# A change to a kernel

A Trainium2 kernel in raw Bass. Each change is traced through the code before it is run; then its result is given, and at the end why.

## The inputs

From the reference program:

~~~python
kernel_name = 'mk_xattn_ffn_d1_seqx_r8_4ef74f'
~~~

The reference program's inputs, by name, type and shape:

~~~text
x: float32 [32, 128, 128]
ctx_1024: float32 [32, 128, 128]
mask_BxS2_bf1: bool [32, 128]
L0_xattn_Wq: float32 [128, 128]
L0_xattn_Wkv: float32 [256, 128]
L0_xattn_Wc: float32 [128, 128]
L0_ffn_router_w: float32 [8, 128]
L0_ffn_w1: float32 [8, 512, 128]
L0_ffn_b1: float32 [8, 512]
L0_ffn_w2: float32 [8, 128, 512]
L0_ffn_b2: float32 [8, 128]
~~~

## The kernel

This version passes the check below. Parts that the changes do not touch are left out, as marked.

~~~python
from contextlib import ExitStack
import concourse.bass as bass
from concourse import mybir
F32 = mybir.dt.float32
BF16 = mybir.dt.bfloat16
U8 = mybir.dt.uint8
ALU = mybir.AluOpType
ACT = mybir.ActivationFunctionType
AX = mybir.AxisListType
P = 128
BATCH, SEQ, D = 32, 128, 128
HEADS = 16
HD = D // HEADS
PAIRS = HEADS // 2
GB = 4
GROUPS = BATCH // GB
GT = GB * SEQ
GH = GB * HEADS
EPS = 1e-5
EXPERTS, FF = 8, 512
FC = FF // P
HALF = P // 2
SLOT = 2 * HD
SIDE_ROW = 6 * SLOT
SHIFT_ROW = SIDE_ROW + 3
ROWS = SIDE_ROW + 6
Q_PARTS = (0, 0, 1, 1, 0, 2)
K_PARTS = (0, 1, 0, 1, 2, 0)
UNITS = HEADS // 4
# ... lines 30 to 36 stand in the diff
    for _ in range(3):
        bits = np.array(rest, np.float32).view(np.uint32)
        top = np.array((int(bits) & 0xFFFF0000), np.uint32).view(np.float32)
        parts.append(float(top))
        rest = np.float32(rest - top)
    return parts
def xattn_ffn(nc, x, ctx_t, mask, mask_t, wq_t, wkv_t, wc_t, router_t, w1_t, b1_t, w2_t, b2, out):
    stack = ExitStack()
    with stack:
        def sb(name, shape, dt=F32):
            return stack.enter_context(nc.sbuf_tensor(name, shape, dt))
        def ps(name, shape, dt=F32):
            return stack.enter_context(nc.psum_tensor(name, shape, dt))
        def sem(name):
            return stack.enter_context(nc.semaphore(name))
        xs = sb("xs", [P, BATCH, D])
        mask_rows8 = sb("mask_rows8", [GROUPS, GT], U8)
        mask_rows = sb("mask_rows", [GROUPS, GT], BF16)
        key_terms = sb("key_terms", [GROUPS, 6, GT], BF16)
        query_terms = sb("query_terms", [GROUPS, 6, GT], BF16)
        mask_cols8 = sb("mask_cols8", [P, BATCH], U8)
        mask_cols = sb("mask_cols", [P, BATCH])
        wq_sb = sb("wq_sb", [P, D])
        wkv_sb = sb("wkv_sb", [P, 2 * D])
# ... lines 61 to 68 stand in the diff
        var_eps = sb("var_eps", [P, GB])
        minus_half = sb("minus_half", [P, GB])
        zero = sb("zero", [P, 1])
        rstd = sb("rstd", [P, GB])
        qscale = sb("qscale", [P, GB])
        xq = sb("xq", [P, GB, D])
        xq_t = sb("xq_t", [P, GT])
        q32 = sb("q32", [P, GT])
        k32 = sb("k32", [P, GT])
        qpart = [sb(f"qpart{i}", [P, GT], BF16) for i in range(3)]
# ... lines 79 to 93 stand in the diff
        w1_sb = sb("w1_sb", [P, EXPERTS, FF])
        w2_sb = sb("w2_sb", [P, EXPERTS, FC, D])
        b1_sb = sb("b1_sb", [P, EXPERTS, FC])
        b2_sb = sb("b2_sb", [EXPERTS, D])
        iota_i = sb("iota_i", [P, EXPERTS], mybir.dt.int32)
        iota8 = sb("iota8", [P, EXPERTS])
        logits = sb("logits", [P, GB, EXPERTS])
        chosen = [sb(f"chosen{i}", [P, GB, EXPERTS]) for i in range(2)]
        tmp8 = sb("tmp8", [P, GB, EXPERTS])
        masked = sb("masked", [P, GB, EXPERTS])
        top = [sb(f"top{i}", [P, GB]) for i in range(2)]
        index = sb("index", [P, GB])
        gap = sb("gap", [P, GB])
        ratio = sb("ratio", [P, GB])
# ... lines 108 to 120 stand in the diff
        x_loaded = sem("x_loaded")
# ... lines 122 to 130 stand in the diff
        values_set = sem("values_set")
        mask_prep = sem("mask_prep")
        ln_stats = sem("ln_stats")
        ln_moments = sem("ln_moments")
        ln_var = sem("ln_var")
        ln_rstd = sem("ln_rstd")
        ln_scale = sem("ln_scale")
        xq_ready = sem("xq_ready")
        xqt_done = sem("xqt_done")
        xqt_copied = sem("xqt_copied")
        q_done = sem("q_done")
        q_copied = sem("q_copied")
        k_done = sem("k_done")
        k_masked = sem("k_masked")
        v_done = sem("v_done")
        v_copied = sem("v_copied")
        q_split = sem("q_split")
        k_split = sem("k_split")
        smax_done = sem("smax_done")
        max_taken = sem("max_taken")
        shift_split = sem("shift_split")
        shift_turned = sem("shift_turned")
        shift_copied = sem("shift_copied")
# ... lines 154 to 159 stand in the diff
        yt_copied = sem("yt_copied")
        proj_done = sem("proj_done")
        resid_done = sem("resid_done")
        out_stored = sem("out_stored")
        router_steps = sem("router_steps")
        ratio_done = sem("ratio_done")
        logits_done = sem("logits_done")
        gate_done = sem("gate_done")
        gate_copied = sem("gate_copied")
        bias_done = sem("bias_done")
        hidden_done = sem("hidden_done")
        gelu_done = sem("gelu_done")
        expert_done = sem("expert_done")
        expert_added = sem("expert_added")
        ffn_loaded = sem("ffn_loaded")
# ... lines 175 to 181 stand in the diff
        @block.sync
        def _(sp):
            sp.dma_start(mask_rows8[:], mask).then_inc(masks_loaded, 16)
            sp.dma_start(mask_cols8[:], mask_t).then_inc(masks_loaded, 16)
            sp.dma_start(xs[:, 0:GB, :], x[:, 0:GB, :]).then_inc(x_loaded, 16)
            sp.dma_start(xs[:, GB:, :], x[:, GB:, :]).then_inc(x_loaded, 16)
            sp.dma_start(wq_sb[:], wq_t).then_inc(weights_loaded, 16)
            sp.dma_start(wkv_sb[:], wkv_t).then_inc(weights_loaded, 16)
            sp.dma_start(wc_sb[:], wc_t).then_inc(weights_loaded, 16)
            for dst, src in ((router_sb, router_t), (w1_sb, w1_t), (w2_sb, w2_t), (b1_sb, b1_t), (b2_sb, b2)):
                sp.dma_start(dst[:], src).then_inc(ffn_loaded, 16)
            sp.wait_ge(mask_prep, 10)
            sp.dma_start(key_terms_d, key_terms[:]).then_inc(terms_stored, 16)
            sp.dma_start(query_terms_d, query_terms[:]).then_inc(terms_stored, 16)
            sp.dma_start(mask_d, mask_rows[:]).then_inc(terms_stored, 16)
            sp.wait_ge(terms_stored, 48)
# ... lines 198 to 246 stand in the diff
        @block.gpsimd
        def _(pool):
            nc.gpsimd.memset(ident[:], 0.0).then_inc(ident_zero, 1)
            nc.gpsimd.memset(ident_b[:], 0.0).then_inc(ident_zero, 1)
            pool.wait_ge(ident_zero, 2)
            for m in (ident, ident_b):
                nc.gpsimd.affine_select(out=m[:], in_=m[:], compare_op=ALU.not_equal, fill=1.0, base=0,
                                        pattern=[[-1, P]], channel_multiplier=1).then_inc(ident_made, 1)
            nc.gpsimd.iota(iota_i[:], [[1, EXPERTS]], base=EXPERTS, channel_multiplier=0).then_inc(ident_made, 1)
# ... lines 256 to 262 stand in the diff
                pool.wait_ge(src_ready, g + 1)
                nc.gpsimd.tensor_tensor(parts[0][:], src[:], no_shift, ALU.add).then_inc(step, 1)
                pool.wait_ge(step, 4 * g + 1)
                nc.gpsimd.tensor_tensor(rest[:], src[:], parts[0][:], ALU.subtract).then_inc(step, 1)
                pool.wait_ge(step, 4 * g + 2)
# ... lines 268 to 285 stand in the diff
        @block.scalar
        def _(act):
            def copy_xqt(g, first=False):
                act.wait_ge(xqt_done, g + 1)
                if not first:
                    act.wait_ge(q_done, g)
                nc.scalar.activation(xq_t[:], prep[:], ACT.Copy).then_inc(xqt_copied, 1)
            def copy_q(g, first=False):
                act.wait_ge(q_done, g + 1)
                if not first:
                    act.wait_ge(q_split, 4 * g)
                nc.scalar.activation(q32[:], prep[:], ACT.Copy).then_inc(q_copied, 1)
# ... lines 298 to 313 stand in the diff
                    act.wait_ge(attn_done, n - 1 + CREDIT)
                w = HEADS * SEQ // 2
                nc.scalar.activation(probs[np_][:, u * w:(u + 1) * w],
                                     sexp[u][:].rearrange("p i h q -> p (i h q)"), ACT.Exp).then_inc(exp_done, 1)
            def copy_yt(n, first):
                act.wait_ge(yt_done, n + 1 + CREDIT)
# ... lines 320 to 355 stand in the diff
                copy_xqt(g + GROUPS, True)
                act.wait_ge(router_steps, ROUTER_STEPS * g + 10)
                nc.scalar.activation(ratio[:], gap[:], ACT.Exp).then_inc(ratio_done, 1)
                act.wait_ge(gate_done, g + 1)
                nc.scalar.activation(gate_t[:], prep[0:EXPERTS, :], ACT.Copy).then_inc(gate_copied, 1)
                for e in range(EXPERTS):
                    for c in range(FC):
                        m = FC * e + c
                        act.wait_ge(hidden_done, EXPERTS * FC * g + m + 1)
                        if e >= 2:
                            act.wait_ge(expert_done, EXPERTS * g + e - 1)
                        nc.scalar.activation(hidden[e % 2][:, c, :], hidden_ps[m % 4], ACT.Gelu,
                                             bias=b1_sb[:, e, c:c + 1]).then_inc(gelu_done, 1)
        @block.tensor
        def _(pe):
            def turn_xq(g):
                pe.wait_ge(xq_ready, GB * (g + 1))
                for b in range(GB):
                    last = nc.tensor.transpose(prep[:, b * SEQ:(b + 1) * SEQ], xq[:, b, :], ident[:])
                last.then_inc(xqt_done, 1)
            def project_q(g):
# ... lines 377 to 393 stand in the diff
                    pe.wait_ge(max_taken, 4 * UNITS * g + j - 1)
                ks = slice(b * SEQ, (b + 1) * SEQ)
                for i in range(2):
                    for hp in range(2):
                        last = nc.tensor.matmul(smax[j % 2][:, i, hp, :], qstack[gp][0:ROWS, 2 * u + i, hp, ks],
                                                kstack[gp][0:ROWS, 2 * u + i, ks], start=True, stop=True)
                last.then_inc(smax_done, 1)
            def scores_for_exp(n, b, gp, u, free):
                if free:
                    pe.wait_ge(exp_done, 2 * n + u - 1)
                ks = slice(b * SEQ, (b + 1) * SEQ)
                for i in range(4):
                    last = nc.tensor.matmul(sexp[u][:, i, :, :], kstack[gp][0:ROWS, 4 * u + i, ks],
                                            qstack[gp][0:ROWS, 4 * u + i, :, ks], start=True, stop=True)
                last.then_inc(sexp_done, 1)
            def attend(n, b, gp, first):
                pe.wait_ge(exp_done, 2 * n + 2)
# ... lines 411 to 426 stand in the diff
            for g in range(2):
                if g:
                    pe.wait_ge(q_copied, g)
                project_k(g, g)
                pe.wait_ge(k_masked, g + 1)
                turn_xq(g)
                project_q(g)
            pe.wait_ge(q_copied, 2)
            project_v(0, 0)
            stacks_ready(pe, 0, 0)
# ... lines 437 to 489 stand in the diff
            with pe.Fori(0, GROUPS) as g:
                turn_xq(g + GROUPS)
                pe.wait_ge(xqt_copied, g + GROUPS + 1)
                for b in range(GB):
                    last = nc.tensor.matmul(tail[:, b * EXPERTS:(b + 1) * EXPERTS], xq_t[:, b * SEQ:(b + 1) * SEQ],
                                            router_sb[:], start=True, stop=True)
                last.then_inc(logits_done, 1)
                def up(e):
                    for c in range(FC):
                        m = FC * e + c
                        if m >= 4:
                            pe.wait_ge(gelu_done, EXPERTS * FC * g + m - 3)
                        nc.tensor.matmul(hidden_ps[m % 4], w1_sb[:, e, c * P:(c + 1) * P], xq_t[:],
                                         start=True, stop=True).then_inc(hidden_done, 1)
                def down(e):
                    pe.wait_ge(gelu_done, EXPERTS * FC * g + FC * (e + 1))
                    if e >= 2:
                        pe.wait_ge(expert_added, (EXPERTS + 1) * GB * g + GB * e)
                    for b in range(GB):
                        for c in range(FC):
                            last = nc.tensor.matmul(expert_ps[e % 2][:, b, :], hidden[e % 2][:, c, b * SEQ:(b + 1) * SEQ],
                                                    w2_sb[:, e, c, :], start=(c == 0), stop=(c == FC - 1))
                    last.then_inc(expert_done, 1)
                up(0)
                pe.wait_ge(router_steps, ROUTER_STEPS * (g + 1) + 1)
                for b in range(GB):
                    last = nc.tensor.transpose(prep[0:EXPERTS, b * SEQ:(b + 1) * SEQ], gate[:, b, :], ident[:])
                last.then_inc(gate_done, 1)
                pe.wait_ge(gate_copied, g + 1)
                for b in range(GB):
                    last = nc.tensor.matmul(tail[:, b * D:(b + 1) * D], gate_t[:, b * SEQ:(b + 1) * SEQ], b2_sb[:],
                                            start=True, stop=True)
                last.then_inc(bias_done, 1)
# ... lines 523 to 527 left out
        def _(dve):
            steps = [0]
            def step(ins):
                steps[0] += 1
                ins.then_inc(mask_prep, 1)
            dve.sem_inc(resid_done, CREDIT)
            dve.wait_ge(masks_loaded, 32)
            step(nc.vector.tensor_copy(mask_rows[:], mask_rows8[:]))
            step(nc.vector.tensor_scalar(mask_cols[:], mask_cols8[:], float(HD) ** -0.5, None, ALU.mult))
# ... lines 537 to 543 stand in the diff
                step(nc.vector.tensor_copy(query_terms[:, s, :], mask_rows[:]))
            def layernorm_stats(g, done=0):
                for b in range(GB):
                    nc.vector.bn_stats(stats[:, b, :], xs[:, GB * g + b, :]).then_inc(ln_stats, 1)
                dve.wait_ge(ln_stats, GB * (g + done + 1))
                mean_sum, mean_diff, moment_sum, diff_sq = (ln_tmp[:, i, :] for i in range(4))
                nc.vector.tensor_tensor(mean_sum, stats[:, :, 1], stats[:, :, 4], ALU.add).then_inc(ln_moments, 1)
                nc.vector.tensor_tensor(mean_diff, stats[:, :, 1], stats[:, :, 4], ALU.subtract).then_inc(ln_moments, 1)
# ... lines 552 to 559 left out
            def layernorm_apply(g, first=False, done=0):
                dve.wait_ge(ln_rstd, g + done + 1)
                if done:
                    nc.vector.tensor_copy(qscale[:], rstd[:]).then_inc(ln_scale, 1)
                else:
                    nc.vector.tensor_tensor(qscale[:], rstd[:], mask_cols[:, bass.ds(GB * g, GB)], ALU.mult).then_inc(ln_scale, 1)
                dve.wait_ge(ln_scale, g + done + 1)
                if not first:
                    dve.wait_ge(xqt_done, g + done)
                for b in range(GB):
                    nc.vector.tensor_scalar(xq[:, b, :], xs[:, GB * g + b, :], mean[:, b:b + 1], qscale[:, b:b + 1],
# ... lines 571 to 604 stand in the diff
                dve.wait_ge(proj_done, n + 1 + CREDIT)
                nc.vector.tensor_tensor(xs[:, n, :], xs[:, n, :], tail[:, 0:D], ALU.add).then_inc(resid_done, 1)
            dve.wait_ge(x_loaded, 32)
            for g in range(2):
# ... lines 609 to 636 stand in the diff
            nc.vector.tensor_copy(iota8[:], iota_i[:]).then_inc(router_steps, 1)
            with dve.Fori(0, GROUPS) as g:
                dve.wait_ge(resid_done, BATCH + CREDIT)
                layernorm_stats(g, GROUPS)
                layernorm_apply(g, False, GROUPS)
                count = [0]
                def did(ins, wait=True):
# ... lines 644 to 651 left out
                did(nc.vector.tensor_copy(logits[:], tail[:, 0:GB * EXPERTS].rearrange("p (b e) -> p b e", b=GB)))
                for k, src in enumerate((logits, masked)):
                    did(nc.vector.tensor_reduce(top[k][:], src[:], AX.X, ALU.max))
                    if k:
                        did(nc.vector.tensor_tensor(gap[:], top[1][:], top[0][:], ALU.subtract))
                    did(nc.vector.tensor_tensor(tmp8[:], src[:], wide(top[k]), ALU.is_equal))
# ... lines 658 to 667 left out
                did(nc.vector.reciprocal(share[0][:], index[:]))
# ... lines 669 to 674 left out
                for b in range(GB):
                    nc.vector.tensor_tensor(xs[:, GB * g + b, :], xs[:, GB * g + b, :], tail[:, b * D:(b + 1) * D],
# ... lines 677 to 684 left out
def kernel(x, ctx_1024, mask_BxS2_bf1, L0_xattn_Wq, L0_xattn_Wkv, L0_xattn_Wc, L0_ffn_router_w, L0_ffn_w1, L0_ffn_b1,
# ... lines 686 to 692 left out
    def pair_columns(w_t):
        return w_t.reshape(D, PAIRS, 2, HD).transpose(0, 2, 3, 1).reshape(D, D)
    x, ctx = np.asarray(x), np.asarray(ctx_1024)
    mask = np.asarray(mask_BxS2_bf1).view(np.uint8)
    wkv_t = np.asarray(L0_xattn_Wkv).T
    arrays = {
        "x": lay(x.transpose(1, 0, 2)),
        "ctx_t": lay(ctx.transpose(2, 0, 1).reshape(D, BATCH * SEQ)),
        "mask": lay(mask.reshape(GROUPS, GT)),
# ... lines 702 to 707 left out
        "b1_t": lay(np.asarray(L0_ffn_b1).reshape(EXPERTS, FC, P).transpose(2, 0, 1)),
        "w2_t": lay(np.asarray(L0_ffn_w2).reshape(EXPERTS, D, FC, P).transpose(3, 0, 2, 1)),
# ... lines 710 to 714 left out
    out = nc.dram_tensor("out_dram", (SEQ, BATCH, D), mb.dt.float32, kind="ExternalOutput").ap()
# ... lines 716 to 718 left out
~~~

## The check

Each version is built for the chip and then run in the instruction-level simulator with its race detector on. The run must end, and the outputs must be finite and agree with the reference within bounds. A version can fail by a data race, a semaphore race, a deadlock, NaN or inf, wrong values, a read of memory that it has not written, or a refusal by the build. The simulator fills memory that was never written with NaN and refuses most reads of bytes that still belong to an earlier tile. The race detector takes semaphore waits and drains, with what follows from them, as order. Queue order serves between TensorE's matmuls and transposes, except in the row-tile case below; on another engine it does not order a compute instruction's write after an earlier compute instruction's read, whatever the distance. It also counts as data races, when nothing orders them, two engines on one PSUM bank and 32-partition quadrant, reads included; two matmuls from different row tiles of one tiling mode into one bank and quadrant; and two Pool instructions in which different Q7 cores both read or both write the same 16 partitions, the cores being counted from each operand's start partition. A wait on an engine's compute instruction covers its earlier compute instructions. Most reads of SBUF or PSUM bytes last written under another tensor's name are refused, padding included.

## Change 1, to the kernel above

~~~diff
--- before.py
+++ after.py
@@ -30,7 +30,9 @@
 UW = 4 * SEQ
 ROUTER_STEPS = 19
 CREDIT = 1
-S1_SPREAD = (6, 5, 5, 0)
+RING = 3
+LOOPED = 6
+HEADROOM = 32
 def bf16_parts(value):
     import numpy as np
     rest, parts = np.float32(value), []
@@ -61,8 +63,8 @@
         wc_sb = sb("wc_sb", [P, D])
         ident = sb("ident", [P, P])
         ident_b = sb("ident_b", [P, P], BF16)
-        ctx_sb = [sb(f"ctx{i}", [P, GT]) for i in range(2)]
-        kmask = [sb(f"kmask{i}", [P, GT], BF16) for i in range(2)]
+        ctx_sb = [sb(f"ctx{i}", [P, GT]) for i in range(RING)]
+        kmask = [sb(f"kmask{i}", [P, GT], BF16) for i in range(RING)]
         stats = sb("stats", [P, GB, 6])
         mean = sb("mean", [P, GB])
         ln_tmp = sb("ln_tmp", [P, 4, GB])
@@ -79,15 +81,16 @@
         kpart = [sb(f"kpart{i}", [P, GT], BF16) for i in range(3)]
         qrest = sb("qrest", [P, GT])
         krest = sb("krest", [P, GT])
-        qstack = [sb(f"qstack{i}", [P, PAIRS, 2, GT], BF16) for i in range(2)]
-        kstack = [sb(f"kstack{i}", [P, PAIRS, GT], BF16) for i in range(2)]
-        negmax = sb("negmax", [P, PAIRS, 2, GB])
-        shift = sb("shift", [P, 3, GH], BF16)
-        shift_rest = sb("shift_rest", [P, GH])
-        shift_t = sb("shift_t", [P, 2, SEQ], BF16)
+        qstack = [sb(f"qstack{i}", [P, PAIRS, 2, GT], BF16) for i in range(RING)]
+        kstack = [sb(f"kstack{i}", [P, PAIRS, GT], BF16) for i in range(RING)]
+        negmax = sb("negmax", [P, PAIRS, 2])
+        shift = [sb(f"shift{i}", [P, 3, HEADS], BF16) for i in range(2)]
+        shift_rest = sb("shift_rest", [P, HEADS])
+        shift_t = [sb(f"shift_t{i}", [3 * HEADS, SEQ], BF16) for i in range(2)]
         probs = [sb(f"probs{i}", [P, HEADS * SEQ]) for i in range(2)]
-        values = [sb(f"values{i}", [P, GB, HEADS, HD + 1]) for i in range(2)]
+        values = [sb(f"values{i}", [P, GB, HEADS, HEADROOM]) for i in range(RING)]
         denom = sb("denom", [P, HEADS])
+        attn_t = sb("attn_t", [P, HEADS // 4, SEQ])
         y = sb("y", [P, HEADS, HD])
         y_t = sb("y_t", [P, SEQ])
         router_sb = sb("router_sb", [P, EXPERTS])
@@ -108,13 +111,14 @@
         share = [sb(f"share{i}", [P, GB]) for i in range(2)]
         gate = sb("gate", [P, GB, EXPERTS])
         gate_t = sb("gate_t", [EXPERTS, GT])
-        hidden = [sb(f"hidden{i}", [P, FC, GT]) for i in range(2)]
+        hidden = [probs[i][:].rearrange("p (c t) -> p c t", c=FC) for i in range(2)]
         smax = [ps(f"smax{i}", [P, 2, 2, SEQ]) for i in range(2)]
         sexp = [ps(f"sexp{i}", [P, 4, 2, SEQ]) for i in range(2)]
         prep = ps("prep", [P, GT])
         tail = ps("tail", [P, GT])
         shift_ps = prep[:].bitcast(BF16)
-        attn_ps = tail[:, 0:HEADS * (HD + 1)].rearrange("p (h c) -> p h c", c=HD + 1)
+        attn_ps = tail[:].rearrange("p (h q) -> p h q", q=SEQ)
+        heads_ps = tail[:].rearrange("p (h c) -> p h c", c=HEADROOM)
         key_terms_d = nc.dram_tensor("key_terms_d", [GROUPS, 6, GT], BF16, kind="Internal").ap()
         query_terms_d = nc.dram_tensor("query_terms_d", [GROUPS, 6, GT], BF16, kind="Internal").ap()
         mask_d = nc.dram_tensor("mask_d", [GROUPS, GT], BF16, kind="Internal").ap()
@@ -122,9 +126,9 @@
         weights_loaded = sem("weights_loaded")
         masks_loaded = sem("masks_loaded")
         terms_stored = sem("terms_stored")
-        ctx_loaded = [sem(f"ctx_loaded{i}") for i in range(2)]
-        stacks_loaded = [sem(f"stacks_loaded{i}") for i in range(2)]
-        shift_loaded = sem("shift_loaded")
+        ctx_loaded = [sem(f"ctx_loaded{i}") for i in range(RING)]
+        stacks_loaded = [sem(f"stacks_loaded{i}") for i in range(RING)]
+        shift_loaded = [sem(f"shift_loaded{i}") for i in range(2)]
         ident_zero = sem("ident_zero")
         ident_made = sem("ident_made")
         cleared = sem("cleared")
@@ -154,6 +158,8 @@
         sexp_done = sem("sexp_done")
         exp_done = sem("exp_done")
         attn_done = sem("attn_done")
+        attn_copied = sem("attn_copied")
+        heads_done = sem("heads_done")
         denom_done = sem("denom_done")
         y_ready = sem("y_ready")
         yt_done = sem("yt_done")
@@ -175,7 +181,9 @@
         STACK_DMAS = len(K_PARTS) + 2 * len(Q_PARTS) + 2
         neg = bf16_parts(-1e9)
         def stacks_ready(eng, g, gp):
-            eng.wait_ge(stacks_loaded[gp], 16 * STACK_DMAS * ((g - gp) // 2 + 1))
+            eng.wait_ge(stacks_loaded[gp], 16 * STACK_DMAS * ((g - gp) // RING + 1))
+        def ctx_ready(eng, g, gp):
+            eng.wait_ge(ctx_loaded[gp], 32 * ((g - gp) // RING + 1))
         hidden_ps = [sexp[i][:].rearrange("p i h q -> p (i h q)")[:, k * GT:(k + 1) * GT] for i in range(2) for k in range(2)]
         expert_ps = [smax[i][:].rearrange("p i h q -> p (i h) q") for i in range(2)]
         block = stack.enter_context(nc.Block())
@@ -198,49 +206,60 @@
             def load_ctx(g, gp):
                 sp.dma_start(ctx_sb[gp][:], ctx_t[:, bass.ds(g * GT, GT)]).then_inc(ctx_loaded[gp], 16)
                 sp.dma_start(kmask[gp][:], mask_d[bass.ds(g, 1), :].to_broadcast([P, GT])).then_inc(ctx_loaded[gp], 16)
-            def stack_keys(gp):
-                for slot, part in enumerate(K_PARTS):
-                    rows = kstack[gp][SLOT * slot:SLOT * (slot + 1)]
-                    sp.dma_start(rows, kpart[part][:]).then_inc(stacks_loaded[gp], 16)
-            def stack_queries(gp):
-                for slot, part in enumerate(Q_PARTS):
-                    for hp in range(2):
-                        row = SLOT * slot + HD * hp
-                        sp.dma_start(qstack[gp][row:row + HD, :, hp, :],
-                                     qpart[part][HALF * hp:HALF * (hp + 1), :]).then_inc(stacks_loaded[gp], 16)
-            def load_stacks(g, gp, reuse):
-                if reuse:
-                    sp.wait_ge(sexp_done, 8 * (g - 1))
+            def stack_part(gp, part, step, g):
+                sp.wait_ge(k_split if step == "k" else q_split, 4 * g + (1, 3, 4)[part])
+                for slot in range(len(K_PARTS)):
+                    if step == "k" and K_PARTS[slot] == part:
+                        sp.dma_start(kstack[gp][SLOT * slot:SLOT * (slot + 1)], kpart[part][:]).then_inc(stacks_loaded[gp], 16)
+                    if step == "q" and Q_PARTS[slot] == part:
+                        for hp in range(2):
+                            row = SLOT * slot + HD * hp
+                            sp.dma_start(qstack[gp][row:row + HD, :, hp, :],
+                                         qpart[part][HALF * hp:HALF * (hp + 1), :]).then_inc(stacks_loaded[gp], 16)
+            def load_terms(g, gp):
                 for tile, terms, copies in ((kstack[gp], key_terms_d, PAIRS), (qstack[gp], query_terms_d, HEADS)):
                     src = terms[bass.ds(g, 1), :, :].rearrange("g s t -> (g s) t").rearrange("s (o t) -> s o t", o=1)
                     sp.dma_start(tile[SIDE_ROW:ROWS], src.to_broadcast([6, copies, GT])).then_inc(stacks_loaded[gp], 16)
-                sp.wait_ge(k_split, 4 * (g + 1))
-                stack_keys(gp)
-                sp.wait_ge(q_split, 4 * (g + 1))
-                stack_queries(gp)
-            def load_shift(g, gp):
-                sp.wait_ge(shift_copied, 2 * (g + 1))
-                rows = qstack[gp][SHIFT_ROW:ROWS].rearrange("s i h t -> s (i h t)")
-                sp.dma_start(rows[0:2, :], shift_t[:, 0, :]).then_inc(shift_loaded, 16)
-                sp.dma_start(rows[2:3, :], shift_t[0:GH, 1, :]).then_inc(shift_loaded, 16)
+            def load_shift(n, g, gp, b):
+                sp.wait_ge(shift_copied, n + 1)
+                rows = qstack[gp][SHIFT_ROW:ROWS].rearrange("s i h t -> s (i h) t")
+                sp.dma_start(rows[:, :, b * SEQ:(b + 1) * SEQ], shift_t[b % 2][:]).then_inc(shift_loaded[b % 2], 16)
             load_ctx(0, 0)
             load_ctx(1, 1)
-            sp.wait_ge(cleared, 2)
-            load_stacks(0, 0, False)
-            load_stacks(1, 1, False)
-            load_shift(0, 0)
+            sp.wait_ge(cleared, RING)
+            for g in range(2):
+                load_terms(g, g)
+                for side in "kq":
+                    for part in range(3):
+                        stack_part(g, part, side, g)
+            for b in range(GB - 1):
+                load_shift(b, 0, 0, b)
             def group(g, gp, next_group, second_next):
+                ahead, two_ahead = (gp + 1) % RING, (gp + 2) % RING
                 if second_next:
-                    sp.wait_ge(v_copied, g + 1)
-                    load_ctx(g + 2, gp)
+                    load_ctx(g + 2, two_ahead)
+                    sp.wait_ge(sexp_done, 8 * g + 2)
+                    load_terms(g + 2, two_ahead)
+                load_shift(GB * g + 3, g, gp, 3)
                 if second_next:
-                    load_stacks(g + 2, gp, True)
+                    for part in range(3):
+                        stack_part(two_ahead, part, "k", g + 2)
                 if next_group:
-                    load_shift(g + 1, 1 - gp)
-            with sp.Fori(0, GROUPS // 2 - 1) as it:
-                for gp in range(2):
-                    group(2 * it + gp, gp, True, True)
+                    load_shift(GB * g + 4, g + 1, ahead, 0)
+                if second_next:
+                    stack_part(two_ahead, 0, "q", g + 2)
+                if next_group:
+                    load_shift(GB * g + 5, g + 1, ahead, 1)
+                if second_next:
+                    for part in (1, 2):
+                        stack_part(two_ahead, part, "q", g + 2)
+                if next_group:
+                    load_shift(GB * g + 6, g + 1, ahead, 2)
+            with sp.Fori(0, LOOPED // RING) as it:
+                for gp in range(RING):
+                    group(RING * it + gp, gp, True, True)
             group(GROUPS - 2, 0, True, False)
+            group(GROUPS - 1, 1, False, False)
             sp.wait_ge(expert_added, GROUPS * (EXPERTS + 1) * GB)
             sp.dma_start(out, xs[:]).then_inc(out_stored, 16)
             sp.wait_ge(out_stored, 16)
@@ -256,7 +275,7 @@
             nc.gpsimd.memset(minus_half[:], -0.5).then_inc(ident_made, 1)
             nc.gpsimd.memset(zero[:], 0.0).then_inc(ident_made, 1)
             pool.wait_ge(ident_made, 5)
-            for i in range(2):
+            for i in range(RING):
                 nc.gpsimd.memset(values[i][:], 1.0).then_inc(values_set, 1)
             no_shift = zero[:].to_broadcast([P, GT])
             def split(g, src, parts, rest, src_ready, step):
@@ -268,18 +287,18 @@
                 nc.gpsimd.tensor_tensor(parts[1][:], rest[:], no_shift, ALU.add).then_inc(step, 1)
                 pool.wait_ge(step, 4 * g + 3)
                 nc.gpsimd.tensor_tensor(parts[2][:], rest[:], parts[1][:], ALU.subtract).then_inc(step, 1)
-            def splits(g, reuse):
+            def splits(g, gp, reuse):
                 pool.wait_ge(ln_var, g + 1)
                 nc.gpsimd.tensor_tensor(rstd[:], var_eps[:], minus_half[:], ALU.pow).then_inc(ln_rstd, 1)
                 if reuse:
-                    stacks_ready(pool, g - 1, reuse - 1)
+                    stacks_ready(pool, g - 1, (gp - 1) % RING)
                 split(g, k32, kpart, krest, k_masked, k_split)
                 split(g, q32, qpart, qrest, q_copied, q_split)
-            splits(0, 0)
-            splits(1, 1)
-            with pool.Fori(0, GROUPS // 2 - 1) as it:
-                for gp in range(2):
-                    splits(2 * it + gp + 2, 2 - gp)
+            splits(0, 0, False)
+            splits(1, 1, True)
+            with pool.Fori(0, LOOPED // RING) as it:
+                for gp in range(RING):
+                    splits(RING * it + gp + 2, (gp + 2) % RING, True)
             with pool.Fori(0, GROUPS) as g:
                 pool.wait_ge(ln_var, GROUPS + g + 1)
                 nc.gpsimd.tensor_tensor(rstd[:], var_eps[:], minus_half[:], ALU.pow).then_inc(ln_rstd, 1)
@@ -298,16 +317,19 @@
             def copy_v(g, gp, first=False):
                 act.wait_ge(v_done, g + 1)
                 if not first:
-                    act.wait_ge(attn_done, 4 * (g - 1) + CREDIT)
+                    act.wait_ge(attn_done, 4 * (g - 1))
                 nc.scalar.activation(values[gp][:, :, :, 0:HD],
                                      prep[:].rearrange("p (b h d) -> p b h d", b=GB, d=HD),
                                      ACT.Copy).then_inc(v_copied, 1)
-            def copy_shift(g, first=False):
-                act.wait_ge(shift_turned, g + 1)
-                if not first:
-                    act.wait_ge(shift_loaded, 32 * g)
-                nc.scalar.activation(shift_t[:, 0, :], shift_ps[:, 0:SEQ], ACT.Copy).then_inc(shift_copied, 1)
-                nc.scalar.activation(shift_t[0:GH, 1, :], shift_ps[0:GH, SEQ:2 * SEQ], ACT.Copy).then_inc(shift_copied, 1)
+            def copy_shift(n, b, first=False):
+                act.wait_ge(shift_turned, n + 1)
+                if not first:
+                    act.wait_ge(shift_loaded[b % 2], 16 * ((n - b % 2) // 2))
+                nc.scalar.activation(shift_t[b % 2][:], shift_ps[0:3 * HEADS, 0:SEQ], ACT.Copy).then_inc(shift_copied, 1)
+            def copy_attn(n):
+                act.wait_ge(attn_done, n + 1 + CREDIT)
+                act.wait_ge(heads_done, n + CREDIT)
+                nc.scalar.activation(attn_t[:], attn_ps, ACT.Copy).then_inc(attn_copied, 1)
             def exp(n, np_, u, free):
                 act.wait_ge(sexp_done, 2 * n + u + 1)
                 if free:
@@ -320,36 +342,36 @@
                 if not first:
                     act.wait_ge(proj_done, n + CREDIT)
                 nc.scalar.activation(y_t[:], tail[:, 0:SEQ], ACT.Copy).then_inc(yt_copied, 1)
-            act.wait_ge(values_set, 2)
+            act.wait_ge(values_set, RING)
             for g in range(2):
                 copy_xqt(g, g == 0)
                 copy_q(g, g == 0)
             copy_v(0, 0, True)
-            copy_shift(0, True)
+            for b in range(GB - 1):
+                copy_shift(b, b, b < 2)
             for u in range(2):
                 exp(0, 0, u, False)
-            def group(g, gp, next_group, second_next, start=False):
+            def group(g, gp, next_group, second_next):
                 for b in range(GB):
                     n = GB * g + b
-                    last = b == GB - 1 and not next_group
-                    if b == GB - 1:
-                        if next_group:
-                            copy_shift(g + 1)
-                        copy_yt(n, False)
-                    if not last:
+                    more = b < GB - 1 or next_group
+                    copy_attn(n)
+                    if more:
                         exp(n + 1, (b + 1) % 2, 0, True)
-                    if b < GB - 1:
-                        copy_yt(n, False)
-                    if not last:
+                    if b == 0 or next_group:
+                        copy_shift(n + 3, (b + 3) % GB)
+                    copy_yt(n, False)
+                    if more:
                         exp(n + 1, (b + 1) % 2, 1, True)
-                    if b == 0 and next_group:
-                        copy_v(g + 1, 1 - gp, False)
                     if b == 1 and second_next:
                         copy_xqt(g + 2)
+                    if b == 1 and second_next:
                         copy_q(g + 2)
-            with act.Fori(0, GROUPS // 2 - 1) as it:
-                for gp in range(2):
-                    group(2 * it + gp, gp, True, True)
+                    if b == 3 and next_group:
+                        copy_v(g + 1, (gp + 1) % RING)
+            with act.Fori(0, LOOPED // RING) as it:
+                for gp in range(RING):
+                    group(RING * it + gp, gp, True, True)
             group(GROUPS - 2, 0, True, False)
             group(GROUPS - 1, 1, False, False)
             with act.Fori(0, GROUPS) as g:
@@ -377,17 +399,17 @@
                 pe.wait_ge(xqt_copied, g + 1)
                 nc.tensor.matmul(prep[:], wq_sb[:], xq_t[:], start=True, stop=True).then_inc(q_done, 1)
             def project_k(g, gp):
-                pe.wait_ge(ctx_loaded[gp], 32 * ((g - gp) // 2 + 1))
+                ctx_ready(pe, g, gp)
                 nc.tensor.matmul(prep[:], wkv_sb[:, 0:D], ctx_sb[gp][:], start=True, stop=True).then_inc(k_done, 1)
             def project_v(g, gp):
                 for b in range(GB):
                     last = nc.tensor.matmul(prep[:, b * D:(b + 1) * D], ctx_sb[gp][:, b * SEQ:(b + 1) * SEQ],
                                             wkv_sb[:, D:2 * D], start=True, stop=True)
                 last.then_inc(v_done, 1)
-            def turn_shift(g):
-                pe.wait_ge(shift_split, 4 * (g + 1))
-                nc.tensor.transpose(shift_ps[:, 0:SEQ], shift[:, 0:2, :].rearrange("p s c -> p (s c)"), ident_b[:])
-                nc.tensor.transpose(shift_ps[0:GH, SEQ:2 * SEQ], shift[:, 2, :], ident_b[:]).then_inc(shift_turned, 1)
+            def turn_shift(n, b):
+                pe.wait_ge(shift_split, 4 * (n + 1))
+                nc.tensor.transpose(shift_ps[0:3 * HEADS, 0:SEQ], shift[b % 2][:].rearrange("p s c -> p (s c)"),
+                                    ident_b[:]).then_inc(shift_turned, 1)
             def scores_for_max(g, gp, j, free):
                 b, u = divmod(j, UNITS)
                 if free:
@@ -411,16 +433,22 @@
                 if not first:
                     pe.wait_ge(resid_done, n + CREDIT)
                 for h in range(HEADS):
-                    last = nc.tensor.matmul(attn_ps[:, h, :], probs[b % 2][:, h * SEQ:(h + 1) * SEQ],
-                                            values[gp][:, b, h, :], start=True, stop=True)
+                    rows = slice(HEADROOM * (h % 4), HEADROOM * (h % 4 + 1))
+                    last = nc.tensor.matmul(attn_ps[rows, h // 4, :], values[gp][:, b, h, :],
+                                            probs[b % 2][:, h * SEQ:(h + 1) * SEQ], start=True, stop=True)
                 last.then_inc(attn_done, 1)
+            def turn_heads(n):
+                pe.wait_ge(attn_copied, n + 1)
+                for c in range(HEADS // 4):
+                    last = nc.tensor.transpose(tail[:, c * P:(c + 1) * P], attn_t[:, c, :], ident[:])
+                last.then_inc(heads_done, 1)
             def turn_y(n):
                 pe.wait_ge(y_ready, n + 1)
                 nc.tensor.transpose(tail[:, 0:SEQ], y[:].rearrange("p h d -> p (h d)"), ident[:]).then_inc(yt_done, 1)
             def project_y(n):
                 pe.wait_ge(yt_copied, n + 1)
                 nc.tensor.matmul(tail[:, 0:D], y_t[:], wc_sb[:], start=True, stop=True).then_inc(proj_done, 1)
-            for begun in (attn_done, yt_done, proj_done):
+            for begun in (attn_done, heads_done, yt_done, proj_done):
                 pe.sem_inc(begun, CREDIT)
             pe.wait_ge(weights_loaded, 48)
             pe.wait_ge(ident_made, 2)
@@ -437,53 +465,60 @@
             for j in range(4 * UNITS):
                 scores_for_max(0, 0, j, j >= 2)
             pe.wait_ge(v_copied, 1)
-            turn_shift(0)
-            pe.wait_ge(shift_loaded, 32)
+            for b in range(GB - 1):
+                if b:
+                    pe.wait_ge(shift_copied, b)
+                turn_shift(b, b)
+            pe.wait_ge(shift_loaded[0], 16)
             for u in range(2):
                 scores_for_exp(0, 0, 0, u, False)
-            def group(g, gp, next_group, second_next, start=False):
-                j = 0
+            def group(g, gp, next_group, second_next):
+                ahead, two_ahead = (gp + 1) % RING, (gp + 2) % RING
                 for b in range(GB):
                     n = GB * g + b
-                    attend(n, b, gp, start and b == 0)
-                    ngp, nb = (gp, b + 1) if b < GB - 1 else (1 - gp, 0)
                     more = b < GB - 1 or next_group
-                    if b == GB - 1 and next_group:
-                        turn_shift(g + 1)
-                    if b < GB - 1:
+                    ngp, nb = (gp, b + 1) if b < GB - 1 else (ahead, 0)
+                    attend(n, b, gp, False)
+                    if more:
+                        pe.wait_ge(shift_loaded[nb % 2], 16 * ((n + 1 - nb % 2) // 2 + 1))
                         scores_for_exp(n + 1, nb, ngp, 0, True)
-                    turn_y(n)
                     if next_group:
                         if b == 0:
-                            stacks_ready(pe, g + 1, 1 - gp)
-                        for _ in range(S1_SPREAD[b]):
-                            scores_for_max(g + 1, 1 - gp, j, True)
-                            j += 1
-                    if b < GB - 1:
+                            stacks_ready(pe, g + 1, ahead)
+                        for u in range(2):
+                            scores_for_max(g + 1, ahead, UNITS * b + u, True)
+                    turn_heads(n)
+                    if b == 0:
+                        pe.wait_ge(v_copied, g + 1)
+                    elif b == 1 and second_next:
+                        pe.wait_ge(k_masked, g + 3)
+                    elif b == 2 and second_next:
+                        pe.wait_ge(q_copied, g + 3)
+                    elif next_group:
+                        pe.wait_ge(shift_copied, n + 3)
+                    if b == 0 or next_group:
+                        turn_shift(n + 3, (b + 3) % GB)
+                    if more:
                         scores_for_exp(n + 1, nb, ngp, 1, True)
+                    if next_group:
+                        scores_for_max(g + 1, ahead, UNITS * b + 2, True)
+                    turn_y(n)
+                    if b < 2 and second_next or b == 3 and next_group:
+                        pe.wait_ge(shift_copied, n + 4)
+                    if b == 0 and second_next:
+                        project_k(g + 2, two_ahead)
+                    if b == 1 and second_next:
+                        turn_xq(g + 2)
+                    if b == 3 and next_group:
+                        project_v(g + 1, ahead)
+                    if next_group:
+                        scores_for_max(g + 1, ahead, UNITS * b + 3, True)
                     project_y(n)
-                    if b == 0 and next_group:
-                        pe.wait_ge(shift_copied, 2 * (g + 1))
-                        project_v(g + 1, 1 - gp)
-                        if second_next:
-                            pe.wait_ge(v_copied, g + 2)
-                            project_k(g + 2, gp)
                     if b == 1 and second_next:
-                        pe.wait_ge(k_masked, g + 3)
-                        turn_xq(g + 2)
                         project_q(g + 2)
-                    if b == 2 and next_group:
-                        if second_next:
-                            pe.wait_ge(q_copied, g + 3)
-                        else:
-                            pe.wait_ge(v_copied, g + 2)
-                    if b == GB - 1 and next_group:
-                        pe.wait_ge(shift_loaded, 32 * (g + 2))
-                        for u in range(2):
-                            scores_for_exp(n + 1, nb, ngp, u, True)
-            with pe.Fori(0, GROUPS // 2 - 1) as it:
-                for gp in range(2):
-                    group(2 * it + gp, gp, True, True)
+            with pe.Fori(0, LOOPED // RING) as it:
+                for gp in range(RING):
+                    group(RING * it + gp, gp, True, True)
             group(GROUPS - 2, 0, True, False)
             group(GROUPS - 1, 1, False, False)
             pe.wait_ge(ffn_loaded, 5 * 16)
@@ -537,7 +572,7 @@
             step(nc.vector.memset(key_terms[:, 3:6, :], 1.0))
             step(nc.vector.memset(query_terms[:, 3:6, :], 0.0))
             dve.wait_ge(mask_prep, 4)
-            for i in range(2):
+            for i in range(RING):
                 nc.vector.memset(qstack[i][:].bitcast(mybir.dt.uint32), 0).then_inc(cleared, 1)
             for s in range(3):
                 step(nc.vector.tensor_scalar(key_terms[:, s, :], mask_rows[:], -neg[s], neg[s], ALU.mult, ALU.add))
@@ -571,34 +606,35 @@
                                             ALU.subtract, ALU.mult).then_inc(xq_ready, 1)
             def mask_k(g, gp, first=False):
                 dve.wait_ge(k_done, g + 1)
-                dve.wait_ge(ctx_loaded[gp], 32 * ((g - gp) // 2 + 1))
+                ctx_ready(dve, g, gp)
                 if not first:
                     dve.wait_ge(k_split, 4 * g)
                 nc.vector.tensor_tensor(k32[:], prep[:], kmask[gp][:], ALU.mult).then_inc(k_masked, 1)
             def take_max(g, j):
                 b, u = divmod(j, UNITS)
                 dve.wait_ge(smax_done, 4 * UNITS * g + j + 1)
-                dst = negmax[:, 2 * u:2 * u + 2, :, b]
+                dst = negmax[:, 2 * u:2 * u + 2, :]
                 nc.vector.tensor_reduce(dst, smax[j % 2][:], AX.X, ALU.max, negate=True).then_inc(max_taken, 1)
-            def split_shift(g, first=False):
-                dve.wait_ge(max_taken, 4 * UNITS * (g + 1))
-                if not first:
-                    dve.wait_ge(shift_turned, g)
-                src = negmax[:].rearrange("p i h b -> p (i h b)")
-                nc.vector.tensor_copy(shift[:, 0, :], src).then_inc(shift_split, 1)
-                dve.wait_ge(shift_split, 4 * g + 1)
-                nc.vector.tensor_tensor(shift_rest[:], src, shift[:, 0, :], ALU.subtract).then_inc(shift_split, 1)
-                dve.wait_ge(shift_split, 4 * g + 2)
-                nc.vector.tensor_copy(shift[:, 1, :], shift_rest[:]).then_inc(shift_split, 1)
-                dve.wait_ge(shift_split, 4 * g + 3)
-                nc.vector.tensor_tensor(shift[:, 2, :], shift_rest[:], shift[:, 1, :], ALU.subtract).then_inc(shift_split, 1)
+            def split_shift(n, b, first=False):
+                dve.wait_ge(max_taken, UNITS * (n + 1))
+                if not first:
+                    dve.wait_ge(shift_turned, n - 1)
+                src = negmax[:].rearrange("p i h -> p (i h)")
+                part = shift[b % 2]
+                nc.vector.tensor_copy(part[:, 0, :], src).then_inc(shift_split, 1)
+                dve.wait_ge(shift_split, 4 * n + 1)
+                nc.vector.tensor_tensor(shift_rest[:], src, part[:, 0, :], ALU.subtract).then_inc(shift_split, 1)
+                dve.wait_ge(shift_split, 4 * n + 2)
+                nc.vector.tensor_copy(part[:, 1, :], shift_rest[:]).then_inc(shift_split, 1)
+                dve.wait_ge(shift_split, 4 * n + 3)
+                nc.vector.tensor_tensor(part[:, 2, :], shift_rest[:], part[:, 1, :], ALU.subtract).then_inc(shift_split, 1)
             def normalise(n, first=False):
-                dve.wait_ge(attn_done, n + 1 + CREDIT)
-                nc.vector.reciprocal(denom[:], attn_ps[:, :, HD]).then_inc(denom_done, 1)
+                dve.wait_ge(heads_done, n + 1 + CREDIT)
+                nc.vector.reciprocal(denom[:], heads_ps[:, :, HD]).then_inc(denom_done, 1)
                 dve.wait_ge(denom_done, n + 1)
                 if not first:
                     dve.wait_ge(yt_done, n + CREDIT)
-                nc.vector.tensor_tensor(y[:], attn_ps[:, :, 0:HD],
+                nc.vector.tensor_tensor(y[:], heads_ps[:, :, 0:HD],
                                         denom[:].rearrange("p (h o) -> p h o", o=1).to_broadcast([P, HEADS, HD]),
                                         ALU.mult).then_inc(y_ready, 1)
             def residual(n):
@@ -609,28 +645,29 @@
                 layernorm_stats(g)
                 mask_k(g, g, g == 0)
                 layernorm_apply(g, g == 0)
-            for j in range(4 * UNITS):
-                take_max(0, j)
-            split_shift(0, True)
-            def group(g, gp, next_group, second_next, start=False):
-                j = 0
+            for b in range(GB):
+                for u in range(UNITS):
+                    take_max(0, UNITS * b + u)
+                split_shift(b, b, b < 2)
+            def group(g, gp, next_group, second_next):
                 for b in range(GB):
                     n = GB * g + b
-                    normalise(n, start and b == 0)
                     if next_group:
-                        for _ in range(S1_SPREAD[b]):
-                            take_max(g + 1, j)
-                            j += 1
-                        if b == 2:
-                            split_shift(g + 1)
+                        for u in range(2):
+                            take_max(g + 1, UNITS * b + u)
+                    normalise(n)
+                    if next_group:
+                        for u in range(2, UNITS):
+                            take_max(g + 1, UNITS * b + u)
+                        split_shift(n + GB, b)
                     residual(n)
                     if b == 0 and second_next:
                         layernorm_stats(g + 2)
-                        mask_k(g + 2, gp)
+                        mask_k(g + 2, (gp + 2) % RING)
                         layernorm_apply(g + 2)
-            with dve.Fori(0, GROUPS // 2 - 1) as it:
-                for gp in range(2):
-                    group(2 * it + gp, gp, True, True)
+            with dve.Fori(0, LOOPED // RING) as it:
+                for gp in range(RING):
+                    group(RING * it + gp, gp, True, True)
             group(GROUPS - 2, 0, True, False)
             group(GROUPS - 1, 1, False, False)
             assert steps[0] == 10
~~~

### Trace

1. Hunks in order.
- Constants: RING=3, LOOPED=6 and HEADROOM=32 replace S1_SPREAD.
- SBUF: ctx, kmask, qstack, kstack and values go to three slots. negmax, shift and shift_t become per batch. attn_t is new, and hidden becomes a view of probs.
- PSUM: the tail bank gets two views, attn_ps [P,4,128] and heads_ps [P,16,32].
- Semaphores: shift_loaded becomes a pair; attn_copied and heads_done are new.
- SP: stacking per part, load_terms, per-batch load_shift, new group order.
- Pool: splits take slot gp. ACT: copy_shift(n,b) and copy_attn.
- PE: turn_shift(n,b), swapped operands in attend, turn_heads, new prologue and group.
- DVE: per-batch take_max and split_shift; normalise reads heads_ps; new prologue.

2. Does the new attention layout keep the values right? Head h writes partitions 32*(h%4) to +31, column block h//4, with 32-column `values` as the stationary operand. `turn_heads` puts it at column 128*(h//4)+32*(h%4)=32h, which is heads_ps[:,h,:]. Column 8 comes from the 1.0 memset, so it is the denominator. The output start partitions 0/32/64/96 are legal column tiles, and all matmuls read the full 128 rows, so they share one row tile. Each is `start=True, stop=True` with no open accumulation for a cleared written bit to spoil.

3. Ordering on tail for n=0. attend waits `resid_done` >= 1, the credit. copy_attn waits attn_done >= 2 and heads_done >= 1, and turn_heads waits attn_copied >= 1. normalise waits heads_done >= 2, and turn_y waits y_ready >= 1. Every change of owner has a completed wait. attn_t is rewritten only after `act.wait_ge(heads_done, n + CREDIT)`.

4. Is hidden over probs safe? FC*GT = 2048 = HEADS*SEQ fp32 elements, under one tensor name. The first Gelu waits hidden_done, a PE instruction behind all attends, and that wait covers those reads.

5. Ring reuse, g=1: load_ctx(3,0) has no wait of its own. SP has already passed load_shift(6), which waits `shift_copied` >= 7. That needs turn_shift(6) in PE group 0, b=3, behind project_v(0). For the stacks, load_terms(3) overwrites slot 0 after sexp_done >= 10; the last group-0 scores (n=3) bring it to 8. STACK_DMAS = 6+12+2 = 20 matches 6 key, 12 query and 2 term copies, and groups 0, 3 and 6 use slot 0, giving 320, 640 and 960.

6. Space, in bytes per partition.
- xs and masks: 16384+512+1024+6144+6144+32+128 = 30368.
- Weights and identities: 2816, making 33184.
- ctx and kmask: 9216, making 42400. Small LN tiles: 244, making 42644.
- xq, xq_t, q32, k32: 8192. Parts: 6144. Rests: 4096. Running total 61076.
- qstack 49152 and kstack 24576, making 134804. negmax, shift, shift_rest and shift_t: 832, making 135636.
- probs 16384 and values 24576, making 176596. denom, attn_t, y, y_t: 3136, making 179732.
- w1 and w2: 32768. router, b1, b2 and iotas: 736. Router temporaries: 880. gate_t: 2048. Total 216164.

7. Does 216164 fit? The Trainium skill's SBUF page gives 224 KiB active (229376) and about 208 KiB (212992) once the 16 KiB descriptor scratch for GpSimd-issued DMAs is taken. The total fits the first and exceeds the second by 3172. The lines that construct `nc` and could size that scratch are left out, and no printed DMA is issued from Pool. This remains a real possibility of a refusal, not settled by the printed lines.

8. DVE prologue, by hand. For each b: take_max 4b to 4b+3, then `split_shift(b, b, b < 2)`. b=0 and b=1 pass first=True. At b=2, first=False. The max_taken wait is for 12, which take_max 0..11 supplies. Next comes `dve.wait_ge(shift_turned, n - 1)`, that is shift_turned >= 1. take_max(0,12) stands behind it in the DVE queue.

9. Who raises shift_turned to 1? Only turn_shift does. The credit loop covers `(attn_done, heads_done, yt_done, proj_done)`, not shift_turned. In the PE prologue the first turn_shift stands after `for j in range(4 * UNITS): scores_for_max(0, 0, j, j >= 2)`, with 4*UNITS = 16, and after the v_copied wait.

10. Can PE finish those 16? scores_for_max waits `max_taken` >= j-1. j=12 needs 11 and j=13 needs 12, both available. j=14 needs 13. The thirteenth increment is take_max(0,12), which DVE cannot reach before shift_turned is 1. PE cannot reach turn_shift(0) before j=14 passes.

11. Could another engine break the cycle? ACT only copies after shift_turned. SP waits on shift_copied, and Pool touches neither semaphore. The two smax buffers give the lead of two scores already counted. The cycle PE(max_taken >= 13) → DVE(shift_turned >= 1) → PE is independent of timing and data.

12. Steady state, briefly. In group 0, split_shift(4) waits shift_turned >= 3, supplied by the PE prologue. split_shift(5) waits for 4, raised by turn_shift(3) in PE b=0, and the max_taken that PE needs comes from take_max calls before it. The loop would move, but is never entered.

13. Weighing. The prologue cycle of steps 8–11 is certain on every schedule. A space refusal would be met earlier, at allocation, but depends on an omitted construction line. No race or wrong layout turned up in the places followed. The forecast is that the kernel hangs in its prologue, PE on max_taken 13 against 12 and DVE on shift_turned 1 against 0; refusal for space is the main alternative.

Verdict before the run: it deadlocks (chance of passing: 3 in 100).

### Result

The version was refused by the build.

~~~text
AssertionError: ran out of SBUF while allocating tensor b2_sb (dt.float32[8, 128]); need 512B, have 64B (base=229280, top=229344)
  line 753, in kernel: xattn_ffn(nc, *args, out)
  line 100, in xattn_ffn: b2_sb = sb("b2_sb", [EXPERTS, D])
  line 49, in sb: return stack.enter_context(nc.sbuf_tensor(name, shape, dt))
~~~

## Trying a fix

Step 7's refusal came: `b2_sb` needs 512B, `have 64B` is 229344 − 229280. With 32-byte padding, `b2_sb` through `gate_t` need 3616, so 3552 must be freed. `gate_t` over `attn_t` and one shared rest free 4096. The patch also cures steps 8–11's cycle and an unordered `values` read.

~~~diff
--- before.py
+++ after.py
@@ -81,5 +81,5 @@
         kpart = [sb(f"kpart{i}", [P, GT], BF16) for i in range(3)]
         qrest = sb("qrest", [P, GT])
-        krest = sb("krest", [P, GT])
+        krest = qrest
         qstack = [sb(f"qstack{i}", [P, PAIRS, 2, GT], BF16) for i in range(RING)]
         kstack = [sb(f"kstack{i}", [P, PAIRS, GT], BF16) for i in range(RING)]
@@ -111,5 +111,5 @@
         share = [sb(f"share{i}", [P, GB]) for i in range(2)]
         gate = sb("gate", [P, GB, EXPERTS])
-        gate_t = sb("gate_t", [EXPERTS, GT])
+        gate_t = attn_t[0:EXPERTS].rearrange("p c s -> p (c s)")
         hidden = [probs[i][:].rearrange("p (c t) -> p c t", c=FC) for i in range(2)]
         smax = [ps(f"smax{i}", [P, 2, 2, SEQ]) for i in range(2)]
@@ -463,11 +463,12 @@
             project_v(0, 0)
             stacks_ready(pe, 0, 0)
-            for j in range(4 * UNITS):
-                scores_for_max(0, 0, j, j >= 2)
             pe.wait_ge(v_copied, 1)
-            for b in range(GB - 1):
-                if b:
-                    pe.wait_ge(shift_copied, b)
-                turn_shift(b, b)
+            for b in range(GB):
+                for j in range(UNITS * b, UNITS * (b + 1)):
+                    scores_for_max(0, 0, j, j >= 2)
+                if b < GB - 1:
+                    if b:
+                        pe.wait_ge(shift_copied, b)
+                    turn_shift(b, b)
             pe.wait_ge(shift_loaded[0], 16)
             for u in range(2):
@@ -479,4 +480,6 @@
                     more = b < GB - 1 or next_group
                     ngp, nb = (gp, b + 1) if b < GB - 1 else (ahead, 0)
+                    if b == 0:
+                        pe.wait_ge(v_copied, g + 1)
                     attend(n, b, gp, False)
                     if more:
~~~

About 544 bytes stay free. The q split's `step` wait orders `qrest` after the k split, and `gate_done` orders `gate_t` after `turn_heads`. Interleaved `turn_shift` raises `shift_turned` before `split_shift(2)` needs it. `exp_done` does not cover `copy_v`, issued after the exps, so `attend` now waits `v_copied`. That wait closes no cycle, since `project_v` comes earlier. Remaining risks are division by RING on loop values and an overlooked race; passing is likelier than not. Chance of passing: 75 in 100.

The patched version passed the check.

The run confirms that the patched version builds and passes; it was not run on a chip. The patch cures the refusal: 212068 declared bytes are below about 208 KiB. No run tested the hunks for the cycle or the `values` read alone. The ring and the layout stay. The wait for `v_copied` >= 1 now precedes all prologue scores, though only `turn_shift(0, 0)` needs it, which gives up that overlap. The later `v_copied` wait at `b == 0` is now redundant.

## Why change 1 failed

The deciding rule is on the Trainium skill's SBUF page: 224 KiB active, about 208 KiB (212992) usable after the scratch. Before the change the declarations summed to 183460. The third `ctx_sb`, `kmask`, `qstack` and `kstack` slots add 27648, `values` 19968 and `attn_t` 2048; `hidden` over `probs` gives back 16384 and the per-batch shift tiles 576.

The unordered `values` read breaks a second rule: a wait covers the awaited ACT instruction and earlier ones, not later ones. ACT issues `copy_v` after both exps that the next `attend` awaits. Before the change, PE waited for `v_copied` >= g + 2 inside group g, ahead of the next group's `attend`. The prologue cycle was absent because one `split_shift` followed all sixteen `take_max` calls. Neither was run alone.

On a chip. The build refuses this version, so no program exists and nothing reaches a chip.

The trace in hindsight. Step 7 had the right total, 216164 against 212992, but held the refusal open because the scratch might not be taken: "no printed DMA is issued from Pool". The page subtracts the 16 KiB without that condition. Step 13 then ranked the hang first, although allocation comes before any instruction can wait.

The cycle of steps 8 to 11 holds on paper (not run). The patched version lacks it: its PE prologue calls `turn_shift(b, b)` after each of the first three batches of scores.

The trace also missed a race: step 13 reports none "in the places followed", and the read of `values` was not among them. In `group`, PE's wait for `v_copied` >= g + 1 came only after `attend`, so `values` could be read before the copy landed (not run). The patched version puts that wait ahead of `attend` at `b == 0`.

To carry over. When a change adds or enlarges SBUF tensors, sum every declaration in bytes against about 208 KiB, with the 16 KiB scratch taken even if no DMA is issued from Pool. Rank an overrun ahead of any runtime fault, since allocation happens first.
